# A change to a kernel

A Trainium2 kernel in raw Bass. Each change is traced through the code before it is run; then its result is given, and at the end why.

## The inputs

From the reference program:

~~~python
kernel_name = 'mk_perceiver_d2_seqx_r8_e969d4'
~~~

The reference program's inputs, by name, type and shape:

~~~text
x: float32 [16, 64, 256]
ctx_512: float32 [16, 128, 64]
L0_xattn_Wq: float32 [2048, 256]
L0_xattn_w_kc_q: float32 [16, 128, 192]
L0_xattn_w_kc_kv: float32 [16, 128, 64]
L0_xattn_W_qr: float32 [16, 192, 64]
L0_xattn_W_kr: float32 [16, 64, 64]
L0_xattn_Wo: float32 [256, 2048]
L0_attn_Wq: float32 [256, 256]
L0_attn_Wk: float32 [256, 256]
L0_attn_Wv: float32 [256, 256]
L0_attn_Wo: float32 [256, 256]
L0_ffn_SU_ug: float32 [256]
L0_ffn_SU_dp: float32 [1024]
L0_ffn_Wscale_ug: float32 [2048]
L0_ffn_Wscale_dp: float32 [256]
L0_ffn_W_up: float32 [1024, 256]
L0_ffn_W_gate: float32 [1024, 256]
L0_ffn_W_down: float32 [256, 1024]
L1_xattn_Wq: float32 [256, 256]
L1_xattn_Wkv_expand: float32 [512, 64]
L1_xattn_Wout: float32 [256, 256]
L1_attn_W_qkv: float32 [8192, 256]
L1_attn_W_z: float32 [4096, 256]
L1_attn_W_a: float32 [32, 256]
L1_attn_W_b: float32 [32, 256]
L1_attn_conv_w: float32 [8192, 4]
L1_attn_A_log: float32 [32]
L1_attn_dt_bias: float32 [32]
L1_attn_norm_w: float32 [128]
L1_attn_W_out: float32 [256, 4096]
L1_ffn_gate_w: float32 [32, 256]
L1_ffn_Wg: float32 [32, 96, 256]
L1_ffn_Wu: float32 [32, 96, 256]
L1_ffn_Wd: float32 [32, 256, 96]
~~~

## The kernel

This version passes the check below. Parts that the changes do not touch are left out, as marked.

~~~python
import numpy as np
import concourse.bass as bass
from concourse import mybir
from contextlib import ExitStack
F32 = mybir.dt.float32
ALU = mybir.AluOpType
ACT = mybir.ActivationFunctionType
AX = mybir.AxisListType
P = 128
B, S, D = 16, 64, 256
TILES = B * S // P
DC = D // P
# ... lines 13 to 19 left out
HK, HV, DK = 16, 32, 128
# ... lines 21 to 37 left out
        return np.repeat(np.sin(f), 2, axis=-1), np.repeat(np.cos(f), 2, axis=-1)
# ... lines 39 to 69 left out
def build(nc, d, out):
    root = ExitStack()
    with root:
# ... lines 73 to 98 left out
        acc, th = flow[:, 0, :, :], flow[:, 1, :, :]
        PS = root.enter_context(nc.psum_tensor("PS", [P, 8, 512], F32))
# ... lines 101 to 123 left out
def phase1(nc, d, sb, semaphores, C, over, X, HT, PS, con, carrier, bn, mv, ve, rstd, hn, kvr, kvT, ctT, TTd, W2, weights, early, b1, q):
# ... lines 125 to 127 left out
    with ExitStack() as ctx:
# ... lines 129 to 148 left out
        def qbank(f, t):
            return 2 + 3 * f + t
        def view(ap):
            return ap.rearrange("p (b s) -> p b s", s=S)
        with nc.Block() as block:
# ... lines 154 to 364 left out
            def _(v):
# ... lines 366 to 417 left out
                def butterfly(k):
                    flat = dn[:, :, :].rearrange("p c n -> p (c n)")
                    src, dst = ((flat, b1[:, 0, :]), (b1[:, 0, :], b1[:, 1, :]), (b1[:, 1, :], flat))[k]
                    a0 = src.rearrange("p (g two n) -> p g two n", two=2, n=D << k)
# ... lines 422 to 446 left out
def phase2(nc, d, sb, semaphores, C, over, each, X, HT, PS, carrier, bn, mv, ve, rstd, hn, kvr, kvT, ctT, TTd, W2, weights, early, yA, acc, th, b1, q):
# ... lines 448 to 450 left out
    with ExitStack() as ctx:
# ... lines 452 to 487 left out
        wk, wv, wz, wc, wo, nw, wab, al, dtb = early
        with nc.Block() as block:
# ... lines 490 to 501 left out
            def _(pe):
# ... lines 503 to 555 left out
                def project(t, a):
                    p, n = at(t)
                    wq = aw[:, :, 0:D] if a == 0 else xw[:, :, 0:D]
                    pe.wait_ge(s[f"hT{p}"], n * 4 + 2 * a + 1)
                    for c in range(DC):
                        for k in range(DC):
                            mm = pe.matmul(PS[:, 2 * p, c * P:(c + 1) * P], wq[:, k, c * P:(c + 1) * P], hT[:, p, k, :],
                                           start=(k == 0), stop=(k == DC - 1))
                    for c in range(DC):
                        if a == 0:
                            for k in range(DC):
                                mm = pe.matmul(PS[:, 2 * p, D + c * P:D + (c + 1) * P], aw[:, k, D + c * P:D + (c + 1) * P], hT[:, p, k, :],
                                               start=(k == 0), stop=(k == DC - 1))
                        else:
                            mm = pe.matmul(PS[:, 2 * p, D + c * P:D + (c + 1) * P], xkv[:, c * P:(c + 1) * P],
                                           ctT[:, t, :, :], start=True, stop=True)
                    mm.then_inc(s[f"qk{p}"], 1)
                    if a == 0:
                        for k in range(DC):
                            mm = pe.matmul(PS[:, 2 * p + 1, 0:D], hT[:, p, k, :], aw[:, k, 2 * D:3 * D], start=(k == 0), stop=(k == DC - 1))
                    else:
                        mm = pe.matmul(PS[:, 2 * p + 1, 0:D], ctT[:, t, :, :].rearrange("p b s -> p (b s)"), xkv[:, D:2 * D], start=True, stop=True)
                    mm.then_inc(s[f"vm{p}"], 1)
                def scores(t, a):
                    p, n = at(t)
                    pe.wait_ge(s[f"kb{p}"], n * 2 + a + 1)
                    pe.wait_ge(s[f"vv{p}"], (n * 2 + a) * 4 + 4)
                    for c in range(DC):
                        for b in range(2):
                            for r in range(2):
                                rows = slice(64 * r, 64 * r + 64)
                                mm = pe.matmul(PS[64 * b:64 * b + S, 2 * p + r, c * 256:(c + 1) * 256], qT[rows, p, c, b * S:(b + 1) * S],
                                               keys(p)[rows, 2 * c + b, :, :].rearrange("p h s -> p (h s)"), start=True, stop=True)
                    mm.then_inc(s[f"sc{p}"], 1)
# ... lines 590 to 605 left out
                def project_out(t, a):
                    p, n = at(t)
                    wo = aw[:, :, 3 * D:4 * D] if a == 0 else xw[:, :, D:2 * D]
# ... lines 609 to 686 left out
            def _(a):
# ... lines 688 to 752 left out
                def tanh(t, b):
                    p, n = at(t)
                    a.wait_ge(s[f"ug{p}"], n * 2 + b + 1)
                    a.activation(b2[:, p, b * 512:(b + 1) * 512], bank(p, 1), ACT.Tanh, scale=0.5).then_inc(s[f"th{p}"], 1)
# ... lines 757 to 810 left out
            def _(v):
# ... lines 812 to 869 left out
                def w_conv(k):
                    for i in range(3):
                        a0 = acc[:, k % 2, :].rearrange("p (b s) -> p b s", s=S)[:, :, i + 1:S]
                        p0 = PS[:, k % 2, :].rearrange("p (b s) -> p b s", s=S)[:, :, 0:S - 1 - i]
# ... lines 874 to 916 left out
def phase3(nc, d, sb, semaphores, C, over, each, X, HT, PS, carrier, early, yA, acc, th, bn, mv, ve, rstd, hn, wg0):
    TK = B * S
    with ExitStack() as ctx:
        ga = sb(ctx, "ga", [P, TILES, 2 * HV])
        wk, wv, wz, wc, wo, nw, wab, al, dtb = early
# ... lines 922 to 939 left out
        so = sb(ctx, "so", [P, 2, TK])
        ogT = sb(ctx, "ogT", [P, 2, TK])
        z2 = sb(ctx, "z2", [P, TILES, 2, DK])
# ... lines 943 to 953 left out
        T = sb(ctx, "T", [P, 2, TILES, S])
# ... lines 955 to 957 left out
        Ms = sb(ctx, "Ms", [P, 2, TILES, S])
        V = sb(ctx, "V", [P, 2, TILES, DK])
# ... lines 960 to 972 stand in the diff
        def qbank(h, q):
            return PLACE[q] % 2 if h == 0 else QB[q]
        def flows(h, q):
            return PLACE[q] % 2 if h == 0 else q % 2
# ... lines 977 to 979 left out
        def wide(b0):
            return PS[:, b0:b0 + 2, :].rearrange("p k n -> p (k n)")
        def bank(k):
            return PS[:, k, :].rearrange("p (n s) -> p n s", s=S)
        def pairs(c):
            return wide(2).rearrange("p (n c t) -> p n c t", c=2, t=S)[:, :, c, :]
        def obank(hv):
            return 4 if hv == 0 else 6
        def zbank(j, m):
            if j == 0:
                return (5, 7, 5, 5)[m]
            return ZB[m] if j < LAST else (1, 0, 1, 0)[m]
# ... lines 992 to 1001 left out
        with nc.Block() as block:
            @block.sync
            def _(sp):
# ... lines 1005 to 1012 left out
                def load_out(h):
                    o = KW + VW + ZW
                    sp.dma_start(wo[:, :, :].rearrange("p c n -> p (c n)"), head(h)[:, o:o + 2 * D]).then_inc(s["oin"], 16)
                def load_taps(h):
                    sp.dma_start(wc[:, h % 2, :], head(h)[:, KW + VW + ZW + 2 * D:]).then_inc(s["cin"], 16)
# ... lines 1018 to 1052 left out
                def step(j):
# ... lines 1054 to 1068 left out
                    if j > 0:
                        sp.wait_ge(s["wo"], j * 2)
# ... lines 1071 to 1076 left out
                sp.sem_inc(s["conv"], 3 * AHEAD)
# ... lines 1078 to 1083 left out
                sp.dma_start(wg0[:, :, :, :, :], d["moe_gu"][:, 0:PIECE, :, :, :]).then_inc(s["gin"], 16)
                for j in range(HK):
                    step(j)
                sp.wait_ge(s["gin"], 16)
            @block.tensor
            def _(pe):
                def project(h, q):
                    c, f = q // 2, q % 2
                    if q == 0:
                        pe.wait_ge(s["win"], h * 16 + 16)
                    if q == 4:
                        pe.wait_ge(s["vin"], h * 16 + 16)
                    if h == 0:
                        pe.wait_ge(s["conv"], 3 * PLACE[q] - 3)
                    elif q == 7:
                        pe.wait_ge(s["conv"], h * 24 + 21)
                    elif q >= 2:
                        pe.wait_ge(s["conv"], h * 24 + q * 3 - 3)
                    elif h == 1:
                        pe.wait_ge(s["conv"], (21, 24)[q])
# ... lines 1104 to 1110 stand in the diff
                        mm = pe.matmul(PS[:, qbank(h, q), :], w[:, o:o + DK], HT[:, k, f * 512:(f + 1) * 512],
                                       start=(k == 0), stop=(k == DC - 1))
                    mm.then_inc(s["pj"], 1)
                def project_z(j, m):
                    if m == 0:
                        pe.wait_ge(s["zin"], j * 16 + 16)
                    if j == 0 and m == 0:
                        pe.wait_ge(s["ab_v"], 2)
                    elif j == 0 and m == 1:
                        pe.wait_ge(s["e"], 2)
                    elif j == 0:
# ... lines 1122 to 1129 stand in the diff
                        n = 2 * m + w
                        for k in range(DC):
                            mm = pe.matmul(PS[:, zbank(j, m), w * 256:(w + 1) * 256], HT[:, k, n * P:(n + 1) * P],
                                           wz[:, k * 2 * DK:(k + 1) * 2 * DK], start=(k == 0), stop=(k == DC - 1))
                    mm.then_inc(s["zz"], 1)
                def place(hv, b):
                    return 64 * b if hv == 0 else 64 * (1 - b)
                def decay_sums(h):
                    for hv in range(2):
                        pe.wait_ge(s["gm"], h * 2 + hv + 1)
                        if hv == 0 and h == 1:
                            pe.wait_ge(s["e"], 2)
                            pe.wait_ge(s["z2"], 2)
                        elif hv == 0 and h == 2:
                            pe.wait_ge(s["gz"], 1)
                        elif hv == 0 and h > 2:
                            pe.wait_ge(s["xa"], h * 2 - 4)
                        if h == 0:
                            pe.matmul(PS[:, 6 + hv, :], C("after"), flat(gm[:, hv, :, :]), start=True, stop=True).then_inc(s["dps"], 1)
                    if h > 0:
                        for c in range(4):
                            for b in range(2):
                                for hv in range(2):
                                    r, w = slice(64 * b, 64 * b + S), slice(place(hv, b), place(hv, b) + S)
# ... lines 1154 to 1160 stand in the diff
                    if h > 1:
                        pe.wait_ge(s["ogs"], h * 2 - 3)
                    for n in range(TILES):
                        for b in range(2):
                            o = n * P + b * S
# ... lines 1166 to 1171 stand in the diff
                        pe.wait_ge(s["ogs"], h * 2 - 2)
                    for n in range(TILES):
                        for b in range(2):
                            o = n * P + b * S
                            mm = pe.matmul(PS[64 * b:64 * b + S, 2 + n // 4, (n % 4) * P:(n % 4 + 1) * P], y(0, 1, o, S)[:, 0, :],
                                           y(0, 2, o, S), start=True, stop=True)
                    mm.then_inc(s["kk"], 1)
                def turn_v(h, hv):
                    pe.wait_ge(s["y"], h * NQ + 6 + 2 * hv)
                    if hv == 1:
                        pe.wait_ge(s["vc"], h * 2 + 1)
                    elif h < 2:
                        pe.wait_ge(s["av"], h * 2 + 2)
                        pe.wait_ge(s["pd"], h * 2 + 2)
                    else:
                        pe.wait_ge(s["xa"], h * 2 - 3)
                    for n in range(TILES):
                        mm = pe.transpose(PS[:, 2 + n // 4, (n % 4) * P:(n % 4 + 1) * P], y(2 + hv, 3 + hv, n * P, P)[:, 0, :], C("ident"))
                    mm.then_inc(s["vt"], 1)
                def cross(j):
                    pe.wait_ge(s["t16"], j * 64 + 64)
                    if j + 1 < HK:
                        pe.wait_ge(s["e"], j * 2 + 4)
                    else:
                        pe.wait_ge(s["xa"], j * 2 - 2)
# ... lines 1197 to 1203 left out
                def grow(j):
                    pe.wait_ge(s["xs"], j * 3 + 2)
# ... lines 1206 to 1212 left out
                    mm.then_inc(s["yy"], 1)
                def lower_cross(j):
                    pe.wait_ge(s["tu"], j + 1)
                    pe.wait_ge(s["todd"], j * 64 + 64)
                    for n in range(TILES):
                        for b in range(2):
                            for hv in range(2):
                                r, w = slice(64 * b, 64 * b + S), place(hv, b)
                                mm = pe.matmul(PS[w:w + S, 6 + hv, n * 2 * SUB:(n + 1) * 2 * SUB], AT[r, j % 2, hv, n, :], T[r, hv, n, 0:2 * SUB],
# ... lines 1222 to 1227 stand in the diff
                    if j + 1 < HK:
                        pe.wait_ge(s["dg"], j * 2 + 3)
                    else:
                        pe.wait_ge(s["ogs"], j * 2)
                    for n in range(TILES):
                        for b in range(2):
                            for hv in range(2):
                                r, w = slice(64 * b, 64 * b + S), place(hv, b)
                                mm = pe.matmul(PS[w:w + S, 4 + hv, n * S:(n + 1) * S], T[r, hv, n, :], PT[r, j % 2, hv, n, :],
                                               start=(n == 0), stop=(n == TILES - 1))
                    mm.then_inc(s["mt"], 2)
                def correct(j):
                    pe.wait_ge(s["xs"], j * 3 + 3)
                    pe.wait_ge(s["zs"], j + 1)
# ... lines 1242 to 1247 left out
                    mm.then_inc(s["ct"], 1)
                def outs(j):
                    pe.wait_ge(s["mss"], j * 2 + 2)
                    pe.wait_ge(s["vc"], j * 2 + 2)
# ... lines 1252 to 1260 left out
                def turn_out(g, hv):
                    pe.wait_ge(s[f"og{hv}"], g + 1)
                    if hv == 1:
                        if g < LAST:
                            pe.wait_ge(s["vc"], g * 2 + 4)
                        else:
                            pe.wait_ge(s["xa"], g * 2 - 1)
# ... lines 1268 to 1270 left out
                    mm.then_inc(s["ogt"], 1)
                def project_out(g, m):
                    if m == 0:
                        pe.wait_ge(s["ogs"], g * 2 + 2)
                        pe.wait_ge(s["wof"], g + 1)
# ... lines 1276 to 1278 left out
                    if m == 2 and g < LAST:
                        pe.wait_ge(s["gz"], g * 2 + 3)
                    if m == 2 and g == LAST:
                        pe.wait_ge(s["xa"], g * 2)
                    for w in range(2):
                        n = 2 * m + w
                        for hv in range(2):
                            mm = pe.matmul(PS[:, wbank(m), w * D:(w + 1) * D], ogT[:, hv, n * P:(n + 1) * P], wo[:, hv, :],
                                           start=(hv == 0), stop=(hv == 1))
                    if m % 2:
                        mm.then_inc(s["wo"], 1)
                def step(j):
                    h, g = j + 1, j - 1
                    project(h, 0)
                    project(h, 1)
                    turn_v(j, 1)
                    decay_sums(h)
                    project(h, 2)
                    project(h, 3)
                    turn_out(g, 0)
# ... lines 1299 to 1315 stand in the diff
                        project_out(g, m)
                    turn_v(h, 0)
# ... lines 1318 to 1323 left out
                project_ab()
                project(0, 1)
# ... lines 1326 to 1332 stand in the diff
                project_z(0, 1)
                turn_v(0, 0)
                def first():
                    project(1, 0)
                    turn_v(0, 1)
                    project(1, 1)
                    project_z(0, 2)
                    decay_sums(1)
                    project(1, 2)
                    project_z(0, 3)
# ... lines 1343 to 1349 stand in the diff
                    mix(0)
                    project(1, 6)
                    correct(0)
                    project(1, 7)
                    outs(0)
                    turn_v(1, 0)
                def last():
                    j, g = LAST, LAST - 1
                    turn_v(j, 1)
                    project_z(j, 0)
                    turn_out(g, 0)
                    project_z(j, 1)
                    turn_out(g, 1)
                    cross(j)
                    project_z(j, 2)
# ... lines 1365 to 1383 left out
            def _(a):
                def tap(h, q):
                    c, f = q // 2, q % 2
                    if q == 0:
                        a.wait_ge(s["cin"], h * 16 + 16)
                    a.wait_ge(s["pj"], nth(h, q) + 1)
                    a.wait_ge(s["y"], nth(h, q) - 1)
                    a.activation(acc[:, flows(h, q), :], PS[:, qbank(h, q), :], ACT.Copy, scale=wc[:, h % 2, 4 * c + 3:4 * c + 4]).then_inc(s["tap"], 1)
                def tanh(h, q):
                    a.wait_ge(s["conv"], nth(h, q) * 3 + 3)
                    a.activation(th[:, flows(h, q), :], acc[:, flows(h, q), :], ACT.Tanh, scale=0.5).then_inc(s["th"], 1)
                def tanh_z(j, m):
                    a.wait_ge(s["zz"], j * 4 + m + 1)
                    if j * 4 + m >= 2:
                        a.wait_ge(s["z2"], j * 4 + m - 1)
                    a.activation(thz[:, m % 2, :], PS[:, zbank(j, m), :], ACT.Tanh, scale=0.5).then_inc(s["zt"], 1)
# ... lines 1400 to 1405 left out
                def keep_X(j):
                    a.wait_ge(s["x"], j * 2 + 1)
                    for c in range(2):
                        a.activation(Xs[:, :, c * SUB:(c + 1) * SUB].rearrange("p (h n) s -> p h n s", h=2),
                                     PS[:, 6:8, 0:256].rearrange("p h (n c s) -> p h n c s", c=2, s=SUB)[:, :, :, c, :], ACT.Copy,
                                     scale=C("rows")[:, c:c + 1]).then_inc(s["xs"], 1)
                def keep_lower(j):
                    a.wait_ge(s["x"], j * 2 + 2)
                    a.activation(flat2(Xs[:, :, :]).rearrange("p (h n) -> p h n", h=2), PS[:, 6:8, 0:256], ACT.Copy, scale=C("rows")[:, 2:3]).then_inc(s["xs"], 1)
                def keep_Z(j):
                    a.wait_ge(s["mt"], j * 2 + 2)
                    a.activation(matrices(Zs[:, :, :, :]), wide(4).rearrange("p (m s) -> p m s", s=S)[:, :, 2 * SUB:S],
                                 ACT.Copy).then_inc(s["zs"], 1)
# ... lines 1419 to 1426 stand in the diff
                        a.wait_ge(s["o"], h * 2 - 2 + hv + 1)
                    if hv == 0:
                        a.activation(flat(V[:, 0, :, :]), wide(2), ACT.Copy).then_inc(s["vc"], 1)
                    else:
                        a.activation(flat(V[64:P, 1, :, :]), wide(2)[0:64, :], ACT.Copy)
                        a.activation(flat(V[0:64, 1, :, :]), wide(2)[64:P, :], ACT.Copy).then_inc(s["vc"], 1)
                def swap_scale(h):
                    a.wait_ge(s["rr"], h * 3 + 3)
                    if h > 1:
                        a.wait_ge(s["mss"], h * 2 - 2)
                    a.activation(skx[64:P, h % 2, :], sk[0:64, h % 2, :], ACT.Copy)
                    a.activation(skx[0:64, h % 2, :], sk[64:P, h % 2, :], ACT.Copy).then_inc(s["sx"], 1)
                def scale_wo(g):
                    a.wait_ge(s["oin"], g * 16 + 16)
                    a.activation(wo[:, :, :], wo[:, :, :], ACT.Copy, scale=nw[:, :]).then_inc(s["wof"], 1)
                def keep_out(g, hv):
                    a.wait_ge(s["ogt"], g * 2 + hv + 1)
                    if g > 0:
                        a.wait_ge(s["wo"], g * 2)
                    a.activation(ogT[:, hv, :], wide(4 if hv == 0 else 2), ACT.Copy).then_inc(s["ogs"], 1)
                def step(j):
                    h, g = j + 1, j - 1
                    tap(h, 0)
                    tap(h, 1)
# ... lines 1451 to 1482 stand in the diff
                a.activation(al[:, :], al[:, :], ACT.Exp).then_inc(s["ab_a"], 1)
                tap(0, 1)
# ... lines 1485 to 1489 left out
                tap(0, 3)
                tanh(0, 1)
                tanh(0, 3)
                tap(0, 5)
                tanh(0, 5)
# ... lines 1495 to 1498 left out
                tap(0, 6)
                tanh(0, 6)
# ... lines 1501 to 1503 left out
                a.activation(gs[0:64, :, :], other[64:P], ACT.Copy).then_inc(s["gsw"], 1)
# ... lines 1505 to 1510 left out
                def first():
# ... lines 1512 to 1514 left out
                    tanh(1, 0)
                    tanh_z(0, 2)
                    decays(1)
                    tap(1, 2)
                    tanh(1, 1)
                    tanh_z(0, 3)
                    tap(1, 3)
                    tanh(1, 2)
                    tap(1, 4)
                    tanh(1, 3)
                    keep_X(0)
                    tanh(1, 4)
                    tap(1, 5)
                    tanh(1, 5)
                    keep_lower(0)
                    keep_Z(0)
                    tap(1, 6)
                    tanh(1, 6)
# ... lines 1533 to 1539 stand in the diff
                    j, g = LAST, LAST - 1
                    keep_v(j, 1)
                    tanh_z(j, 0)
                    keep_out(g, 0)
                    tanh_z(j, 1)
                    keep_out(g, 1)
                    scale_wo(g)
                    keep_X(j)
                    tanh_z(j, 2)
# ... lines 1549 to 1555 stand in the diff
                    step(j)
                last()
                scale_wo(LAST)
                keep_out(LAST, 0)
            @block.gpsimd
            def _(g):
                g.memset(T[:, :, :, :], 0.0).then_inc(s["zero"], 1)
                g.memset(TT16[:, :, :, :], 0.0).then_inc(s["zero"], 1)
# ... lines 1564 to 1567 left out
                def decays(h):
                    if h > 0:
                        g.wait_ge(s["dps"], h * 2)
                    for hv in range(2):
                        g.wait_ge(s["gj"], h * 2 + 2)
# ... lines 1573 to 1578 stand in the diff
                    g.wait_ge(s["rk"], h * 2 + 1)
                    for hv in range(2):
                        g.tensor_tensor(dd[:, hv, :], gj[:, par, :, 2 + hv], rk[:, par, :], ALU.mult).then_inc(s["rr"], 1)
                    for hv in range(2):
                        g.wait_ge(s["rr"], h * 3 + 1 + hv)
                        g.wait_ge(s["e"], h * 2 + hv + 1)
# ... lines 1585 to 1590 stand in the diff
                            g.wait_ge(s["pd"], h * 2)
                        g.tensor_tensor(Et[:, hv, :, :], Ed[:, hv, :, :], over(C("upper"), TILES), ALU.mult).then_inc(s["et"], 1)
                    g.tensor_tensor(sk[:, par, :], nm[:, 0:TILES], C("phalf"), ALU.pow).then_inc(s["rr"], 1)
                def substitute(h):
                    if h > 0:
                        g.wait_ge(s["d3"], h * 16)
                    g.tensor_copy(ti[:, 0, :, :], C("eye16").rearrange("p (t s) -> p t s", s=SUB)).then_inc(s["sub"], 1)
                    g.wait_ge(s["sin"], h * 128 + 128)
                    for c in range(SUB - 1):
                        n, m = SUB - 1 - c, c + 1
                        t = tm[:, 0:n * m].rearrange("p (i k) -> p i k", k=m)
                        g.wait_ge(s["sub"], h * NS + 2 * c + 1)
                        g.tensor_tensor(t, each(sy[:, c, c + 1:SUB], m), over(ti[:, 0, c, 0:m], n), ALU.mult).then_inc(s["sub"], 1)
                        g.wait_ge(s["sub"], h * NS + 2 * c + 2)
                        g.tensor_tensor(ti[:, 0, c + 1:SUB, 0:m], ti[:, 0, c + 1:SUB, 0:m], t, ALU.subtract).then_inc(s["sub"], 1)
                    g.wait_ge(s["sub"], h * NS + NS - 1)
                    g.tensor_copy(ti[:, 1, :, :], ti[:, 0, :, :].rearrange("p t s -> p s t")).then_inc(s["sub"], 1)
                def gates(j):
                    g.wait_ge(s["ms"], j * 3 + 3)
                    g.tensor_tensor(ms[:, :, :].rearrange("p h n -> p (h n)"), ms[:, :, :].rearrange("p h n -> p (h n)"),
                                    C("mhalf")[:, 0:2 * TILES], ALU.pow).then_inc(s["fz"], 1)
                    g.wait_ge(s["fz"], j + 1)
                    for hv in range(2 if j < LAST else 1):
                        g.wait_ge(s["gz"], j * 2 + 2 - hv)
                        g.tensor_tensor(dl[:, hv, :, :], dl[:, hv, :, :], each(ms[:, hv, :], DK), ALU.mult).then_inc(s[f"og{hv}"], 1)
                g.wait_ge(s["ab_a"], 1)
                g.tensor_scalar(eb, eb, 1.0, None, ALU.add).then_inc(s["ab_b"], 1)
# ... lines 1618 to 1622 left out
                g.tensor_tensor(av, av, ea, ALU.add).then_inc(s["ab_p"], 1)
# ... lines 1624 to 1629 left out
                    g.tensor_tensor(gm[:, hv, :, :], over(C("upper"), TILES), each(gj[:, 0, :, hv], S), ALU.mult).then_inc(s["gm"], 1)
                g.wait_ge(s["ab_r"], 1)
# ... lines 1632 to 1637 stand in the diff
                substitute(0)
                for j in range(HK):
                    if j > 0:
# ... lines 1641 to 1671 stand in the diff
                    if h > 0:
                        if q == 0:
                            v.wait_ge(s["kk"], h)
                        if q == 4 or q == 6:
                            v.wait_ge(s["vt"], h * 2 - 1 + (q - 4) // 2)
                    k = flows(h, q)
                    v.scalar_tensor_tensor((yA, yB)[f][:, c, :], th[:, k, :], 1.0, acc[:, k, :],
                                           ALU.add, ALU.mult).then_inc(s["y"], 1)
                def silu_z(j, m):
                    v.wait_ge(s["zt"], j * 4 + m + 1)
                    if m == 0 and j > 0:
# ... lines 1683 to 1691 stand in the diff
                        v.wait_ge(s["rr"], h * 3)
                    v.wait_ge(s["dg"], h * 2 + 2)
                    v.tensor_reduce(nm[:, :], matrices(dg[:, :, :, :]), AX.X, ALU.add).then_inc(s["nr"], 1)
                    v.wait_ge(s["nr"], h + 1)
                    v.tensor_scalar(nm[:, :], nm[:, :], 4e-12, None, ALU.max).then_inc(s["nm"], 1)
                    v.wait_ge(s["nm"], h + 1)
                    v.reciprocal(rk[:, h % 2, :], nm[:, 0:TILES]).then_inc(s["rk"], 1)
                    v.tensor_scalar(eq[:, h % 2, :], nm[:, TILES:2 * TILES], 1e-6, None, ALU.mult).then_inc(s["rk"], 1)
                def make_A(h, hv):
                    v.wait_ge(s["kk"], h + 1)
                    if h > 1:
                        v.wait_ge(s["mt"], h * 2 - 2)
# ... lines 1704 to 1708 left out
                def update(j):
                    v.wait_ge(s["yy"], j + 1)
                    t = T[:, :, :, :].rearrange("p h n (a c s) -> p h n a c s", a=2, c=2)[:, :, :, :, 0, :].rearrange("p h n a s -> p h (n a) s")
                    v.tensor_tensor(t, t, PS[:, 6:8, 256:512].rearrange("p h (m s) -> p h m s", s=SUB), ALU.subtract).then_inc(s["tu"], 1)
                def keep_M(j, hv):
                    v.wait_ge(s["ct"], j + 1)
                    if hv == 1:
                        v.wait_ge(s["sx"], j + 1)
                    scale = (sk, skx)[hv]
                    v.tensor_tensor(Ms[:, hv, :, :], bank(4 + hv), each(scale[:, j % 2, :], S), ALU.mult).then_inc(s["mss"], 1)
                def residual(g, m):
                    v.wait_ge(s["wo"], g * 2 + m + 1)
# ... lines 1721 to 1733 stand in the diff
                def level(j):
                    v.wait_ge(s["ms"], j * 3 + 2)
                    v.wait_ge(s["rk"], j * 2 + 2)
                    v.scalar_tensor_tensor(ms[:, :, :], ms[:, :, :], 1.0 / (4 * DK * DK), over(eq[:, j % 2, :], 2), ALU.mult, ALU.add).then_inc(s["ms"], 1)
                def step(j):
                    h, g = j + 1, j - 1
                    conv(h, 0)
                    conv(h, 1)
                    silu(h, 0)
                    silu(h, 1)
                    conv(h, 2)
                    conv(h, 3)
# ... lines 1746 to 1778 stand in the diff
                v.tensor_scalar(bv, ps[:, :, HV:2 * HV], -1.0, 80.0, ALU.mult, ALU.min).then_inc(s["ab_v"], 1)
                conv(0, 1)
                conv(0, 3)
                silu(0, 1)
                silu(0, 3)
# ... lines 1784 to 1789 stand in the diff
                for hv in range(2):
                    make_A(0, hv)
                silu(0, 6)
                for hv in range(2):
                    make_P(0, hv)
                silu_z(0, 0)
                conv(0, 7)
                silu_z(0, 1)
                silu(0, 7)
                def first():
                    conv(1, 0)
                    conv(1, 1)
                    silu(1, 0)
                    silu_z(0, 2)
                    conv(1, 2)
                    silu(1, 1)
                    silu_z(0, 3)
                    conv(1, 3)
# ... lines 1808 to 1813 stand in the diff
                    conv(1, 5)
                    silu(1, 5)
                    make_A(1, 0)
                    make_A(1, 1)
                    conv(1, 6)
                    silu(1, 6)
                    make_P(1, 0)
                    make_P(1, 1)
                    for hv in range(2):
                        keep_M(0, hv)
# ... lines 1824 to 1831 stand in the diff
                    j, g = LAST, LAST - 1
                    silu_z(j, 0)
                    silu_z(j, 1)
                    update(j)
                    silu_z(j, 2)
                    silu_z(j, 3)
# ... lines 1838 to 1844 stand in the diff
                    gate(j, 0)
                    v.wait_ge(s["fz"], j + 1)
                    v.wait_ge(s["gz"], j * 2 + 2)
                    v.tensor_tensor(dl[:, 1, :, :], dl[:, 1, :, :], each(ms[:, 1, :], DK), ALU.mult).then_inc(s["og1"], 1)
                    residual(g, 1)
                def keep_second_out():
                    v.wait_ge(s["ogt"], LAST * 2 + 2)
                    v.wait_ge(s["wo"], LAST * 2)
                    v.tensor_copy(ogT[:, 1, :], wide(2)).then_inc(s["ogs"], 1)
                def stats(t):
                    v.bn_stats(bn[:, t, :], X[:, t, :]).then_inc(s["nst"], 1)
                    v.wait_ge(s["nst"], 2 * t + 1)
                    v.memset(carrier[:, :], 0.0)
                    v.bn_aggr(mv[:, t, :], bn[:, t, :]).then_inc(s["nst"], 1)
# ... lines 1859 to 1864 left out
                v.wait_ge(s["xa"], LAST * 2 + 1)
                for t in range(4):
                    stats(t)
                v.wait_ge(s["nst"], 8)
                v.tensor_scalar(ve[:, :, 0], mv[:, :, 1], 1e-5, None, ALU.add).then_inc(s["nst"], 1)
                residual(LAST, 1)
                v.wait_ge(s["nrt"], 1)
                for t in range(4):
                    v.tensor_scalar(hn[:, t, :], X[:, t, :], mv[:, t, 0:1], rstd[:, t, :], ALU.subtract, ALU.mult)
def phase4(nc, d, sb, semaphores, C, over, each, X, HT, PS, carrier, bn, mv, ve, rstd, hn, wg0, out):
# ... lines 1875 to 1880 left out
    with ExitStack() as ctx:
# ... lines 1882 to 1896 left out
        def acc(t):
# ... lines 1898 to 1904 left out
        with nc.Block() as block:
# ... lines 1906 to 2006 left out
            def _(a):
# ... lines 2008 to 2017 left out
                def tanh(i):
                    a.wait_ge(s["gu"], i + 1)
                    if i >= 2:
                        a.wait_ge(s["y"], 2 * i - 3)
                    a.activation(th[:, i % 2, :], PS[:, 2 * (i % 2), :], ACT.Tanh, scale=0.5).then_inc(s["th"], 1)
# ... lines 2023 to 2125 left out
def layouts(i):
# ... lines 2127 to 2153 left out
    wo = chunks(T(g["L1_attn_W_out"].T))
# ... lines 2155 to 2185 left out
~~~

## The check

Each version is built for the chip and then run in the instruction-level simulator with its race detector on. The run must end, and the outputs must be finite and agree with the reference within bounds. A version can fail by a data race, a semaphore race, a deadlock, NaN or inf, wrong values, a read of memory that it has not written, or a refusal by the build. The simulator fills memory that was never written with NaN and refuses most reads of bytes that still belong to an earlier tile.

## Change 1, to the kernel above

~~~diff
--- before.py
+++ after.py
@@ -960,13 +960,13 @@
         dl = sb(ctx, "dl", [P, 2, TILES, DK])
         ms = sb(ctx, "ms", [P, 2, TILES])
         s = semaphores(ctx, "ab_mm ab_v ab_a ab_p ab_b ab_g ab_r win vin zin cin oin nin nws pj tap conv th y zz zt z2 u16 qq kk dg nr nm rr rk gj gm dps e ed et av pd "
-                            "d1 sin sub d3 t16 x xs yy tu mt zs ct mss o us ms gz fz og0 og1 ogt ogs wo xa todd gsw wof vt vc zero sx gin nst nrt nap", "p3_")
+                            "d1 sin sub d3 t16 x xs yy tu mt zs ct mss o us0 us1 ms gz fz og0 og1 ogt ogs wo xa todd gsw wof vt vc zero sx gin nst nrt nap", "p3_")
         NQ = 8
         NS = 2 * SUB
         QB = (0, 1, 0, 1, 0, 1, 0, 0)
         AHEAD = 3
         PLACE = (0, 3, 1, 4, 2, 5, 6, 7)
-        ZB = (1, 1, 0, 1)
+        ZB = (1, 1, 1, 0)
         LAST = HK - 1
         def nth(h, q):
             return h * NQ + (PLACE[q] if h == 0 else q)
@@ -1104,7 +1104,7 @@
                     elif h == 2:
                         pe.wait_ge(s["conv"], (48, 42)[q])
                     elif h > 2:
-                        pe.wait_ge(s["z2"], h * 4 + q - 5)
+                        pe.wait_ge(s["z2"], h * 4 - 4)
                     w = wk if q < 4 else wv
                     for k in range(DC):
                         o = k * 2 * DK + (c % 2) * DK
@@ -1122,8 +1122,8 @@
                         pe.wait_ge(s["z2"], (1, 3)[m - 2])
                     elif j == LAST:
                         pe.wait_ge(s["z2"], j * 4 + max(0, m - 1))
-                    elif m == 1 or m == 3:
-                        pe.wait_ge(s["z2"], j * 4 + (m + 1) // 2)
+                    elif m == 1 or m == 2:
+                        pe.wait_ge(s["z2"], j * 4 + m)
                     else:
                         pe.wait_ge(s["conv"], j * 24 + (42 if m == 0 else 48))
                     for w in range(2):
@@ -1154,7 +1154,7 @@
                                     mm = pe.matmul(PS[r, 6 + hv, c * P:(c + 1) * P], C("after")[w, w], flat(gm[w, hv, :, :])[:, c * P:(c + 1) * P],
                                                    start=True, stop=True)
                         mm.then_inc(s["dps"], 2)
-                def scores(h):
+                def scores_q(h):
                     pe.wait_ge(s["y"], h * NQ + (4 if h > 0 else 5))
                     if h > 0:
                         pe.wait_ge(s["dg"], h * 2)
@@ -1166,6 +1166,7 @@
                             mm = pe.matmul(PS[64 * b:64 * b + S, 4, n * S:(n + 1) * S], y(1, 2, o, S)[:, 0, :], y(1, 2, o, S)[:, 0, :],
                                            start=True, stop=True)
                     mm.then_inc(s["qq"], 1)
+                def scores_k(h):
                     if h == 1:
                         pe.wait_ge(s["vc"], 2)
                     if h > 1:
@@ -1222,6 +1223,8 @@
                                                start=True, stop=True)
                     mm.then_inc(s["x"], 1)
                 def mix(j):
+                    pe.wait_ge(s["tu"], j + 1)
+                    pe.wait_ge(s["todd"], j * 64 + 64)
                     pe.wait_ge(s["pd"], j * 2 + 2)
                     if j == 0:
                         pe.wait_ge(s["z2"], 4)
@@ -1299,17 +1302,18 @@
                     cross(j)
                     turn_out(g, 1)
                     project(h, 4)
+                    project(h, 5)
+                    scores_q(h)
                     grow(j)
-                    scores(h)
-                    project(h, 5)
+                    scores_k(h)
                     project(h, 6)
+                    mix(j)
                     lower_cross(j)
-                    mix(j)
                     project_z(j, 0)
+                    project(h, 7)
                     correct(j)
-                    project(h, 7)
+                    project_z(j, 1)
                     outs(j)
-                    project_z(j, 1)
                     project_z(j, 2)
                     project_z(j, 3)
                     for m in range(4):
@@ -1326,7 +1330,8 @@
                 project(0, 3)
                 project(0, 5)
                 decay_sums(0)
-                scores(0)
+                scores_q(0)
+                scores_k(0)
                 project(0, 6)
                 project_z(0, 0)
                 project(0, 7)
@@ -1343,7 +1348,8 @@
                     project(1, 3)
                     project(1, 4)
                     cross(0)
-                    scores(1)
+                    scores_q(1)
+                    scores_k(1)
                     grow(0)
                     project(1, 5)
                     lower_cross(0)
@@ -1419,8 +1425,8 @@
                 def square_o(j, hv):
                     a.wait_ge(s["o"], j * 2 + hv + 1)
                     if j > 0:
-                        a.wait_ge(s["ms"], j * 3 - 2 + hv)
-                    a.activation(so[:, hv, :], wide(obank(hv)), ACT.Square).then_inc(s["us"], 1)
+                        a.wait_ge(s["ms"], j * 3 - 1 - hv)
+                    a.activation(so[:, hv, :], wide(obank(hv)), ACT.Square).then_inc(s[f"us{hv}"], 1)
                 def keep_v(h, hv):
                     a.wait_ge(s["vt"], h * 2 + hv + 1)
                     if h > 0:
@@ -1451,32 +1457,32 @@
                     keep_v(j, 1)
                     tanh(h, 0)
                     tanh(h, 1)
+                    tap(h, 2)
                     decays(h)
-                    tap(h, 2)
                     tap(h, 3)
                     keep_out(g, 0)
                     tanh(h, 2)
                     keep_X(j)
+                    keep_out(g, 1)
                     tanh(h, 3)
                     tap(h, 4)
-                    keep_out(g, 1)
+                    tap(h, 5)
                     tanh(h, 4)
-                    tap(h, 5)
                     tap(h, 6)
+                    tanh(h, 5)
+                    scale_wo(g)
+                    tanh_z(j, 0)
+                    keep_Z(j)
                     keep_lower(j)
-                    keep_Z(j)
-                    tanh(h, 5)
-                    tanh_z(j, 0)
+                    tanh(h, 6)
                     tap(h, 7)
-                    scale_wo(g)
                     tanh_z(j, 1)
+                    tanh(h, 7)
+                    square_o(j, 1)
+                    tanh_z(j, 2)
+                    tanh_z(j, 3)
                     square_o(j, 0)
-                    tanh_z(j, 2)
-                    square_o(j, 1)
-                    tanh(h, 6)
-                    tanh_z(j, 3)
                     swap_scale(h)
-                    tanh(h, 7)
                     keep_v(h, 0)
                 a.wait_ge(s["ab_v"], 2)
                 a.activation(eb, bv, ACT.Exp).then_inc(s["ab_a"], 1)
@@ -1533,7 +1539,7 @@
                     swap_scale(1)
                     tap(1, 7)
                     tanh(1, 7)
-                    for hv in range(2):
+                    for hv in (1, 0):
                         square_o(0, hv)
                     keep_v(1, 0)
                 def last():
@@ -1549,7 +1555,7 @@
                     keep_lower(j)
                     keep_Z(j)
                     tanh_z(j, 3)
-                    for hv in range(2):
+                    for hv in (1, 0):
                         square_o(j, hv)
                 first()
                 for j in range(1, LAST):
@@ -1573,6 +1579,7 @@
                         g.tensor_tensor(gm[:, hv, :, :], over(C("upper"), TILES), each(gj[:, h % 2, :, hv], S), ALU.mult).then_inc(s["gm"], 1)
                 def clear(j):
                     g.wait_ge(s["mt"], j * 2 + 2)
+                    g.wait_ge(s["x"], j * 2 + 2)
                     g.memset(T[:, :, :, :], 0.0).then_inc(s["zero"], 1)
                 def factors(h):
                     par = h % 2
@@ -1585,6 +1592,8 @@
                         if h > 0:
                             g.wait_ge(s["av"], h * 2)
                         g.tensor_tensor(Ed[:, hv, :, :], E[:, hv, :, :], each(dd[:, hv, :], S), ALU.mult).then_inc(s["ed"], 1)
+                def masked(h):
+                    par = h % 2
                     for hv in range(2):
                         g.wait_ge(s["ed"], h * 2 + hv + 1)
                         if h > 0:
@@ -1632,6 +1641,7 @@
                 g.tensor_copy(gj[:, 0, :, 2:4], ga[:, :, HV:HV + 2]).then_inc(s["gj"], 1)
                 g.wait_ge(s["gj"], 2)
                 factors(0)
+                masked(0)
                 g.wait_ge(s["gsw"], 1)
                 pick(1)
                 decays(1)
@@ -1641,31 +1651,33 @@
                         gates(j - 1)
                     if j + 1 < HK:
                         factors(j + 1)
+                    if 0 < j and j + 1 < HK:
+                        clear(j)
                     if j + 2 < HK:
                         pick(j + 2)
                         decays(j + 2)
+                    if j + 1 < HK:
+                        masked(j + 1)
+                        substitute(j + 1)
                     if j == 0:
-                        substitute(1)
                         clear(0)
-                    elif j + 1 < HK:
-                        clear(j)
-                        substitute(j + 1)
                 gates(LAST)
                 g.wait_ge(s["nst"], 9)
                 g.tensor_tensor(rstd[:, :, 0], ve[:, :, 0], C("mhalf")[:, 0:4], ALU.pow).then_inc(s["nrt"], 1)
             @block.vector
             def _(v):
+                def conv_tap(h, q, k):
+                    c, sh = q // 2, k + 1
+                    a0 = acc[:, flows(h, q), :].rearrange("p (b s) -> p b s", s=S)[:, :, sh:S]
+                    p0 = PS[:, qbank(h, q), :].rearrange("p (b s) -> p b s", s=S)[:, :, 0:S - sh]
+                    if k == 0:
+                        v.wait_ge(s["tap"], nth(h, q) + 1)
+                    else:
+                        v.wait_ge(s["conv"], nth(h, q) * 3 + k)
+                    v.scalar_tensor_tensor(a0, p0, wc[:, h % 2, 4 * c + 2 - k:4 * c + 3 - k], a0, ALU.mult, ALU.add).then_inc(s["conv"], 1)
                 def conv(h, q):
-                    c, f = q // 2, q % 2
                     for k in range(3):
-                        sh = k + 1
-                        a0 = acc[:, flows(h, q), :].rearrange("p (b s) -> p b s", s=S)[:, :, sh:S]
-                        p0 = PS[:, qbank(h, q), :].rearrange("p (b s) -> p b s", s=S)[:, :, 0:S - sh]
-                        if k == 0:
-                            v.wait_ge(s["tap"], nth(h, q) + 1)
-                        else:
-                            v.wait_ge(s["conv"], nth(h, q) * 3 + k)
-                        v.scalar_tensor_tensor(a0, p0, wc[:, h % 2, 4 * c + 2 - k:4 * c + 3 - k], a0, ALU.mult, ALU.add).then_inc(s["conv"], 1)
+                        conv_tap(h, q, k)
                 def silu(h, q):
                     c, f = q // 2, q % 2
                     v.wait_ge(s["th"], nth(h, q) + 1)
@@ -1683,9 +1695,10 @@
                         v.wait_ge(s["gz"], j * 2)
                     v.scalar_tensor_tensor(z2[:, 2 * m:2 * m + 2, :, :].rearrange("p n h c -> p (n h c)"), thz[:, m % 2, :], 1.0,
                                            PS[:, zbank(j, m), :], ALU.add, ALU.mult).then_inc(s["z2"], 1)
-                def norms(h):
+                def norm_q(h):
                     v.wait_ge(s["qq"], h + 1)
                     v.tensor_tensor(dg[:, 1, :, :], bank(4), over(C("eye"), TILES), ALU.mult).then_inc(s["dg"], 1)
+                def norms(h):
                     v.wait_ge(s["kk"], h + 1)
                     v.tensor_tensor(dg[:, 0, :, :], pairs(0), over(C("eye"), TILES), ALU.mult).then_inc(s["dg"], 1)
                     if h > 0:
@@ -1721,13 +1734,13 @@
                     v.tensor_tensor(X[:, 4 * m:4 * m + 4, :], X[:, 4 * m:4 * m + 4, :],
                                     PS[:, wbank(2 * m):wbank(2 * m) + 2, :].rearrange("p k (w c) -> p (k w) c", w=2), ALU.add).then_inc(s["xa"], 1)
                 def sum_o(j, hv):
-                    v.wait_ge(s["us"], j * 2 + hv + 1)
-                    if hv == 0 and j > 0:
+                    v.wait_ge(s[f"us{hv}"], j + 1)
+                    if hv == 1 and j > 0:
                         v.wait_ge(s["fz"], j)
                         v.wait_ge(s["og1"], j)
                     v.tensor_reduce(ms[:, hv, :], so[:, hv, :].rearrange("p (n c) -> p n c", c=DK), AX.X, ALU.add).then_inc(s["ms"], 1)
                 def gate(j, hv):
-                    v.wait_ge(s["us"], j * 2 + hv + 1)
+                    v.wait_ge(s[f"us{hv}"], j + 1)
                     v.wait_ge(s["z2"], j * 4 + 4)
                     v.tensor_tensor(dl[:, hv, :, :], wide(obank(hv)).rearrange("p (n c) -> p n c", c=DK),
                                     z2[:, :, hv, :], ALU.mult).then_inc(s["gz"], 1)
@@ -1746,33 +1759,38 @@
                     silu(h, 2)
                     silu(h, 3)
                     conv(h, 4)
+                    conv_tap(h, 5, 0)
+                    norm_q(h)
+                    conv_tap(h, 5, 1)
+                    silu(h, 4)
                     update(j)
                     norms(h)
-                    silu(h, 4)
-                    conv(h, 5)
+                    conv_tap(h, 5, 2)
                     conv(h, 6)
                     make_A(h, 0)
                     make_A(h, 1)
+                    silu(h, 5)
+                    silu_z(j, 0)
                     for hv in range(2):
                         keep_M(j, hv)
-                    silu(h, 5)
-                    silu_z(j, 0)
-                    conv(h, 7)
+                    conv_tap(h, 7, 0)
+                    silu_z(j, 1)
+                    conv_tap(h, 7, 1)
+                    conv_tap(h, 7, 2)
                     make_P(h, 0)
                     make_P(h, 1)
-                    silu_z(j, 1)
-                    sum_o(j, 0)
+                    silu(h, 6)
                     silu_z(j, 2)
+                    sum_o(j, 1)
                     silu_z(j, 3)
                     gate(j, 1)
-                    sum_o(j, 1)
-                    level(j)
-                    silu(h, 6)
+                    sum_o(j, 0)
+                    gate(j, 0)
                     if g >= 0:
                         residual(g, 0)
                         residual(g, 1)
                     silu(h, 7)
-                    gate(j, 0)
+                    level(j)
                 ps = PS[:, 5, :].rearrange("p (n h) -> p n h", n=TILES)
                 v.wait_ge(s["ab_mm"], 1)
                 v.tensor_tensor(av, ps[:, :, 0:HV], over(dtb[:, :], TILES), ALU.add).then_inc(s["ab_v"], 1)
@@ -1784,6 +1802,7 @@
                 v.wait_ge(s["ab_b"], 1)
                 v.reciprocal(ga[:, :, HV:2 * HV], eb).then_inc(s["ab_r"], 1)
                 conv(0, 5)
+                norm_q(0)
                 norms(0)
                 silu(0, 5)
                 conv(0, 6)
@@ -1808,6 +1827,7 @@
                     silu(1, 2)
                     silu(1, 3)
                     conv(1, 4)
+                    norm_q(1)
                     norms(1)
                     update(0)
                     silu(1, 4)
@@ -1824,8 +1844,8 @@
                     conv(1, 7)
                     silu(1, 7)
                     gate(0, 1)
+                    sum_o(0, 1)
                     sum_o(0, 0)
-                    sum_o(0, 1)
                     level(0)
                     gate(0, 0)
                 def last():
@@ -1838,7 +1858,7 @@
                     for hv in range(2):
                         keep_M(j, hv)
                     residual(g, 0)
-                    for hv in range(2):
+                    for hv in (1, 0):
                         sum_o(j, hv)
                     level(j)
                     gate(j, 1)
~~~

### Trace

1. The diff, hunk by hunk.
 - `us` splits into `us0`/`us1`; `ZB` becomes (1,1,1,0).
 - `project` with h>2 waits `z2` h*4-4 for both q. The `project_z` waits change for m=1, 2 and 3.
 - `scores` splits into `scores_q` (bank 4, `qq`) and `scores_k` (banks 2-3, `kk`).
 - `mix` gains `tu` and `todd` waits and runs before `lower_cross` in the PE step; PE order changes.
 - `square_o` waits `ms` j*3-1-hv, and hv=1 runs first. ACT order changes.
 - `clear` gains an `x` wait. `factors` splits off `masked`, and for j>0 `clear(j)` moves ahead of `pick`, `decays` and `masked`.
 - `conv` splits into `conv_tap`, and `norms` into `norm_q`+`norms`.
 - `sum_o` and `gate` use the split semaphores. Vector order changes.

2. Banks 0 and 1. For 0<j<LAST, z pieces 0, 1, 2 use bank 1 and piece 3 uses bank 0. `project(h,5)` is in bank 1, and 6 and 7 in bank 0. Take j=3, h=4.
 - `project_z(3,0)` waits `conv` 3*24+42=114, which is h*24+18, the end of conv(4,5).
 - m=1 waits `z2` 13, so `silu_z(3,0)` has read bank 1; m=2 waits 14, so piece 1 is read.
 - m=3 falls to `else`: `conv` 120, the end of conv(4,7), so bank 0 is free.
 - `project(5,0)` and `project(5,1)` wait `z2` 16, all of head 3's pieces.
 - For LAST, m=0 and m=1 wait `z2` j*4, which covers the previous head's piece 3 in bank 0 and, since that piece followed conv 7, the flow too.
 No write meets a live reader.

3. Convolution split. Is any tap out of count? `conv_tap(h,5,0)`, `(5,1)` and `(5,2)` wait `tap`, then `conv` nth*3+1 and +2. Between them stand only `norm_q`, `silu(h,4)`, `update` and `norms`, none of which increments `conv`. conv 6 follows tap (5,2). `tap(h,6)` needs `y` h*8+5, given by `silu(h,4)`, which is earlier on Vector. `tap(h,7)` needs h*8+6, given by `silu(h,5)` before `conv_tap(h,7,0)`. Counts agree, and each acc slot is read by its silu before reuse.

4. Bank 4. `scores_q(h)` waits `ogs` h*2-3, so `keep_out(h-2,0)` has read banks 4 and 5. `norm_q` gives `dg` h*2+1. `mix(j)` waits `dg` j*2+3, the same value with h=j+1. `norms` then waits h*2+2, having added the second. `keep_Z` waits `mt`, `correct` waits `zs`, and `outs` waits `mss` j*2+2. Accesses to banks 4 and 5 are chained.

5. `mix` before `lower_cross`: who used `mt` to mean that `lower_cross` had finished?
 - `clear(j)` would zero T under `lower_cross`; the new `g.wait_ge(s["x"], j * 2 + 2)` covers it.
 - `make_A(h)` waits `mt` h*2-2, which is mix(h-2) and no longer covers `lower_cross(h-2)` reading `AT[r, j % 2...]`. It also waits `kk` h+1, from `scores_k(h)` in PE step h-1, issued after `lower_cross(h-2)`. The Trainium skill's TensorE page states that MATMULs complete in program order, so `kk` covers it.
 - `mix` now runs first, and took its T readiness from the earlier waits; its own `tu` and `todd` supply that.
 - Banks 6-7: `lower_cross` waits `tu`, so `update` has read columns 256:512; `grow` waited both `keep_X` reads. `correct` waits `xs` j*3+3, so `keep_lower` has read before `outs`.
 - Xs: `keep_lower` overwrites it after `x` j*2+2, later than `grow` on PE.

6. GpSimd cycle. In iteration j, `clear(j)` now precedes `masked(j+1)`, which feeds `make_P(h)`. Does `lower_cross(j)` need `make_P(h)`? Before it PE has `project(h,5)` (conv 3), `scores_q`, `grow` (`xs`), `scores_k` (`ogs` h*2-2), `project(h,6)` (`conv` h*24+15, conv 4), and `mix` (`pd` j*2+2, the previous head). Vector reaches `norm_q`, `update` and conv 4 before any `et`. `factors(h)` precedes `clear`, so its outputs are there for `make_A`. `decays(j+2)` waits `dps` (j+2)*2, from `decay_sums(j+1)` early in PE step j. No cycle.

7. `masked` and shared small tiles. `sk` is written later. `norms(h+1)` waits `rr` (h+1)*3 before rewriting `nm`, so the pow read is covered. `sk[:, par]` is last read by `keep_M(h-2)` and `swap_scale(h-2)`. For h>2 the wait `pd` h*2 comes from `make_P(h-1)`, after `keep_M(h-2)` in step h-2, whose hv=1 waited `sx`; for h=2 `factors` waits `rk` 5, from `norms(2)`, after `keep_M(0)` in `first`. `par` is defined again in `masked`. `Ed` is rewritten in `factors(h+1)` after its `rk` wait, from `norms(h+1)`, which on Vector follows `make_P(h)` and its `et` wait for `masked(h)`.

8. Output statistics. `ms` after head j-1: `sum_o(.,1)` gives j*3-2, `sum_o(.,0)` gives j*3-1. `square_o(j,1)` waits j*3-2 and `square_o(j,0)` j*3-1; both match. `sum_o(j,1)`, now first, carries `fz` and `og1`; og1 is the later of the two multiplications, so both `ms` halves are free. `first` and `last` use (1, 0) too. `gate(j,1)` precedes `gate(j,0)`, matching `gz` j*2+2-hv. `level` waits j*3+2 and makes j*3+3.

9. Middle step, ACT against Vector against PE.
 - ACT `tanh_z(j,0)` needs `project_z(j,0)`, after `lower_cross`; conv 5 is done by then.
 - `keep_Z` and `keep_lower` follow, then `tap(h,7)` with `silu(h,5)` available.
 - PE `project_z(j,1)` before `outs` needs `silu_z(j,0)`, before `keep_M` on Vector.
 - `square_o(j,1)` needs `outs`, whose `mss` comes before conv 7 on Vector.
 - `silu_z(j,2)`, `sum_o(j,1)`, `silu_z(j,3)`, `gate(j,1)`, `sum_o(j,0)` find their ACT inputs in the order square 1, z 2, z 3, square 0.
 - `project_out(g,2)` waits `gz` g*2+3, which is `gate(j,1)`, before `residual(g,0)`. Everything advances.

10. Banks 6-7 into the next head: `decay_sums(h)` waits `gz` 1 for h=2 (`gate(0,1)`, itself after `us1`) and `xa` h*2-4 beyond, the residual of h-3. `turn_v(h,0)` waits `xa` h*2-3, the read of `residual(g,0)`. Both survive the reorder.

11. Left out: the SP step's DMA waits, the rest of `make_A`, `decays` on ACT and `wbank`. No printed line still names `s["us"]`. One more semaphore is small beside the 256 on the core, of which some are reserved, and no tile is added.

12. Forecast: the riskiest new access is `make_A(h)` overwriting `AT` after `mt` lost its meaning, closed by `v.wait_ge(s["kk"], h + 1)`; T is closed by the new `x` wait in `clear`. No fault was found in the printed lines, so a pass is expected.

Verdict before the run: it passes the check (chance of passing: 85 in 100).

### Result

The version passed the check.

## Why change 1 passed

A near version failed with a data race:

~~~text
RaceCondition: Single-core race (core 0)
WRITE(T) without proper synchronization with prior op READ(T) which is PE instruction #2397, but this WRITE is only synchronized with PE instructions through #2396.
Prior Instruction I-5761 :  PE Matmult wait:S[p3_todd]>=128 out=[dt.float32@PS_set+3072:[[4096, 64], [1, 32]]] in=[dt.float32@T_set:[[1024, 64], [1, 32]], dt.float32@AT_set+1024:[[2048, 64], [1, 64]]] start_tensor_calc=True stop_tensor_calc=True tile_size=(64, 64) tile_position=(0, 0) 
Current Instruction I-12661 :  PL Memset wait:S[p3_mt]>=4 out=[dt.float32@T_set:[[1024, 128], [1, 1024]]] mode=Const constant=0  update:S[p3_zero]++1
~~~

From that version to this one:

~~~diff
--- before.py
+++ after.py
@@ -1580,4 +1580,5 @@
                 def clear(j):
                     g.wait_ge(s["mt"], j * 2 + 2)
+                    g.wait_ge(s["x"], j * 2 + 2)
                     g.memset(T[:, :, :, :], 0.0).then_inc(s["zero"], 1)
                 def factors(h):
~~~

The easiest place to break is the reuse of `T`. In `step(j)` the change puts `mix(j)` ahead of `lower_cross(j)`. `mix` ends with `mm.then_inc(s["mt"], 2)`, so `mt` no longer says that the `T[r, hv, n, 0:2 * SUB]` reads in `lower_cross` are done. `clear(j)` zeroes all of `T` on the Pool queue. The line that keeps it right is `g.wait_ge(s["x"], j * 2 + 2)`, since `lower_cross` ends with the second `x` increment of its head.

The near version differs only by lacking that line. Its message names a Pool memset of `T` with `wait:S[p3_mt]>=4`, which is `clear(1)`. The prior read is PE #2397, a matmul with `wait:S[p3_todd]>=128`, and its output offset 3072 is bank 6. That fits the first matmul of `lower_cross(1)`. The memset was ordered only through #2396, likely the last matmul of `mix(1)`, which raises `mt`. Head 0 keeps the old order in `first()`, so `mt` still suffices there.

The deciding rule comes from the message and the code: a wait covers only instructions up to the one that increments. The other buffer that lost the cover of `mt`, `AT`, is covered by `v.wait_ge(s["kk"], h + 1)`, because `scores_k(h)` is issued after `lower_cross(h-2)` and the Trainium skill's TensorE page has matmuls complete in program order.

On a chip. No chip run of this version is shown, and a pass in the simulator leaves that open.

The trace in hindsight. The forecast was right. Step 5 decided it: it asked who used `mt` to mean that `lower_cross` had finished, and found both `clear` and `make_A`. The near run confirms the `T` half; the `AT` half is settled by the code and the pass. One detail of step 1 is false: for middle heads the `project_z` wait changes for m=2 and m=3 only, because m=1 waited `z2` j*4+1 before the change and still does. Step 2 uses the right values, so nothing rests on the slip. The doubts about deadlock in steps 6 and 9 and about output statistics in step 8 are settled by the pass for the simulator. Steps 5 and 6 rest partly on the unprinted rest of `make_A`, step 5 also on the unprinted body of `correct`, and step 10 on the unprinted `wbank`; step 11 names most of these.

To carry over. When a change swaps two groups of instructions on one engine, list every wait on the semaphore that the formerly last group raises. For each, check that the buffers read or written by the group now issued later are covered by some other wait.
